# A change to a kernel

A Trainium2 kernel in raw Bass. Each change is traced through the code before it is run; then its result is given, and at the end why.

## The inputs

The reference program's inputs, by name, type and shape:

~~~text
L0_attn_resid_pre: float32 [2, 1024, 256]
L0_attn_W_Q: float32 [16, 256, 128]
L0_attn_W_K: float32 [16, 256, 128]
L0_attn_W_V: float32 [16, 256, 128]
L0_attn_W_O: float32 [16, 128, 256]
L0_attn_b_Q: float32 [16, 128]
L0_attn_b_K: float32 [16, 128]
L0_attn_b_V: float32 [16, 128]
L0_attn_b_O: float32 [256]
L0_ffn_lut: float32 [16]
L0_ffn_gate_idx: int32 [688, 256]
L0_ffn_up_idx: int32 [688, 256]
L0_ffn_down_idx: int32 [256, 688]
L1_attn_W_in: float32 [256, 768]
L1_attn_b_in: float32 [768]
L1_attn_W_out: float32 [256, 256]
L1_attn_b_out: float32 [256]
L1_attn_gamma: float32 [256]
L1_attn_beta: float32 [256]
L1_ffn_w_fc: float32 [640, 256]
L1_ffn_w_proj: float32 [256, 640]
~~~

## The kernel

This version passes the check below. Parts that the changes do not touch are left out, as marked.

~~~python
from contextlib import ExitStack
import concourse.bass as bass
from concourse import mybir
F32 = mybir.dt.float32
F32R = mybir.dt.float32r
I32 = mybir.dt.int32
ALU = mybir.AluOpType
ACT = mybir.ActivationFunctionType
AX = mybir.AxisListType
P = 128
B, S, D = 2, 1024, 256
T = B * S // P
KT = D // P
H, DH = 16, 128
CH = 512
EPS = 1e-5
SCALE = float(DH) ** -0.5
INTER = 688
IT = 6
ISIZE = [115] * 4 + [114] * 2
IOFF = [sum(ISIZE[:i]) for i in range(IT)]
LUT = 16
HID = 640
HT = HID // P
class Unit:
    def __init__(self, h, o):
        self.h, self.o = h, o
        self.batch = o % 2
    def __add__(self, d):
        return Unit(self.h, self.o + d)
    def exists(self):
        return not isinstance(self.h, int) or 0 <= 2 * self.h + self.o < 2 * H
    def count(self, n, k):
        return self.h * (2 * n) + (n * self.o + k)
    def head(self, d=0):
        return self.h + (self.o // 2 + d)
    def has_head(self, d=0):
        return not isinstance(self.h, int) or 0 <= self.head(d) < H
def wait(eng, sem, value):
    if not isinstance(value, int) or value > 0:
        eng.wait_ge(sem, value)
def split_products(pe, out, parts, **flags):
    n = len(parts)
    for i, (whi, wlo, xhi, xlo) in enumerate(parts):
        pe.matmul(out, whi, xhi, start=(i == 0), stop=False, **flags)
        pe.matmul(out, whi, xlo, start=False, stop=False, **flags)
        last = pe.matmul(out, wlo, xhi, start=False, stop=(i == n - 1), **flags)
    return last
def front_block(nc, x, idx, lut, b_o, ident_d, acc, xt_hi, xt_lo, ident):
    G = 4
    TG = T // G
    WG = KT * INTER
    WCOLS = 2 * WG + IT * D
    with ExitStack() as ctx:
        def sb(name, shape, dt=F32):
            return ctx.enter_context(nc.sbuf_tensor(name, shape, dt))
        def pb(name, shape):
            return ctx.enter_context(nc.psum_tensor(name, shape, F32))
        def sem(name):
            return ctx.enter_context(nc.semaphore(name))
# ... lines 61 to 110 left out
        PIECES = [(o + i * n, n) for o, n in ((0, WG // 4), (WG, WG // 4), (2 * WG, IT * D // 4))
                  for i in range(4)]
        def candidate(m, j, cols):
            return cand[:, m % 2, j - 1, 0:cols] if j else chosen[:, m % 3, 0:cols]
        block = ctx.enter_context(nc.Block())
        @block.sync
        def _(sp):
            sp.dma_start(lut_sb[:, :], lut[0, :].partition_broadcast(P)).then_inc(lut_in, 16)
            x_v = x.rearrange("(g t p) d -> g p t d", p=P, t=TG)
            for g in range(G):
                sp.dma_start(acc[:, g * TG:(g + 1) * TG, :], x_v[g]).then_inc(x_in[g], 16)
            sp.dma_start(bo[:, :], b_o[0, :].partition_broadcast(P)).then_inc(bo_in, 16)
# ... lines 123 to 131 left out
            def xt_upper(n):
                g, kt = n // KT, n % KT
                act.wait_ge(xt_tr, n + 1)
                act.activation(xt_hi[:, kt, g * CH:(g + 1) * CH], gate[n % 2][:, :],
                               ACT.Copy).then_inc(xt_hi_done, 1)
            def candidates(m):
                cols = PIECES[m][1]
                act.wait_ge(bits_done, 4 * m + 1)
                if m >= 2:
                    act.wait_ge(sel_done, 7 * (m - 1))
                if m >= 3:
                    act.wait_ge(whi_done, m - 2)
                    act.wait_ge(wlo_done, m - 2)
                for j in range(LUT // 2):
                    act.activation(candidate(m, j, cols), bit[:, m % 2, 0, 0:cols], ACT.Identity,
                                   bias=lut_sb[:, 2 * j:2 * j + 1],
                                   scale=dlut[:, j:j + 1]).then_inc(cand_done, 1)
# ... lines 149 to 190 left out
            def bits(m):
                off, cols = PIECES[m]
                if m % 4 == 0:
                    dve.wait_ge(idx_in[m // 4], 16)
                if m >= 2:
                    dve.wait_ge(cand_done, 8 * (m - 1))
                    dve.wait_ge(sel_done, 7 * (m - 1))
                for b in range(4):
                    dve.tensor_scalar(bit[:, m % 2, b, 0:cols], idx_sb[:, off:off + cols], 1 << b, None,
                                       ALU.bitwise_and).then_inc(bits_done, 1)
# ... lines 201 to 278 left out
            def down_products(c, i):
                m = ISIZE[i]
                pe.wait_ge(hlo_done, c * IT + i + 1)
                for t in range(TG):
                    o = down[:, t, 0:D]
                    hi, lo = ht_hi[0:m, i, t * P:(t + 1) * P], ht_lo[0:m, i, t * P:(t + 1) * P]
                    pe.matmul(o, hi, wd_hi[0:m, i, :], start=(i == 0), stop=False)
                    pe.matmul(o, hi, wd_lo[0:m, i, :], start=False, stop=False)
                    last = pe.matmul(o, lo, wd_hi[0:m, i, :], start=False, stop=(i == IT - 1))
                last.then_inc(down_step, 1)
# ... lines 289 to 305 left out
def heads_block(nc, w_qkv, w_o, tri_d, cos_d, sin_d, rec_rows, acc, xt_hi, xt_lo, ident):
    QT = S // P
    K0, Q0, K1, Q1, V0, V1 = range(6)
    KMAT, QMAT = 0, 1
    MQKV = KT * DH
    RAW = 3 * MQKV + 3
    LAG = 2
    TJ = [0, 1, 2, 3, 4, 6, 8, 10, 12]
    JOBS = [("proj", 1, K0), ("tr", -1, 8), ("tr", -1, 9),
# ... lines 315 to 321 left out
    with ExitStack() as ctx:
        def sb(name, shape, dt=F32):
            return ctx.enter_context(nc.sbuf_tensor(name, shape, dt))
        def sem(name):
            return ctx.enter_context(nc.semaphore(name))
# ... lines 327 to 354 left out
        scores = [ctx.enter_context(nc.psum_tensor(f"a_scores{i}", [P, S], F32)) for i in range(2)]
        banks = [ctx.enter_context(nc.psum_tensor(f"a_bank{i}", [P, CH], F32)) for i in range(4)]
# ... lines 357 to 392 left out
        def place(slot, kind, d, k):
            x = JOBS.index((kind, d, k))
            return banks[(slot.o % 2 * len(JOBS) + x) % 4]
        def take_bank(pe, slot, kind, d, k):
# ... lines 397 to 399 left out
            while True:
                if y < 0:
                    unit, y = unit + -1, y + len(JOBS)
                if isinstance(slot.h, int) and 2 * unit.h + unit.o < -1:
                    break
                kind0, d0, k0 = JOBS[y]
                u = unit + d0
                if u.exists():
                    if kind0 == "proj" and k0 < V0:
                        pe.wait_ge(rot_done, u.count(4, k0 + 1))
                    elif kind0 == "proj":
# ... lines 411 to 424 left out
        def _(sp):
            def load_qkv(n):
                wait(sp, wlo_done, n * 2)
                sp.dma_start(raw[:, :], w_qkv[bass.ds(n, 1), :, :].rearrange("o p c -> p (o c)")
                             ).then_inc(raw_in, 16)
            def load_o(n):
                wait(sp, wolo_done, n)
                sp.dma_start(raw_o[:, :], w_o[bass.ds(n, 1), :, :].rearrange("o p c -> p (o c)")
                             ).then_inc(raw_o_in, 16)
            def spread(u, c):
                sp.wait_ge(rec_done, u.count(2, c + 1))
                sp.dma_start(rec_rows[c, :].rearrange("(t p) -> p t", p=P),
                             rec[:, c, :], allow_slow_non_contiguous=True).then_inc(rec_out, 16)
                sp.wait_ge(rec_out, u.count(32, 16 * c + 16))
                sp.dma_start(rec_bc[:, c, :], rec_rows[c, :].partition_broadcast(P)
                             ).then_inc(rec_in[c], 16)
            def slot(u):
                if (u + -1).exists():
                    spread(u + -1, 1)
                if u.o % 2 and u.has_head(2):
                    load_qkv(u.head(2))
                if not u.exists():
                    return
                if u.o % 2 == 0:
                    load_o(u.head())
                spread(u, 0)
# ... lines 451 to 464 left out
        def _(act):
            def weights_qk_hi(n, used):
                act.wait_ge(raw_in, n * 16 + 16)
                wait(act, proj_done, used)
                act.activation(w_hi[:, 0:2, :, :], raw[:, 0:2 * MQKV].rearrange(
                    "p (m k n) -> p m k n", m=2, k=KT), ACT.Copy).then_inc(whi_done, 1)
            def weights_v_hi(n, used, rotated, vts):
                wait(act, proj_done, used)
                wait(act, rot_done, rotated)
                wait(act, vt_done, vts)
                act.activation(bias[:, :], raw[:, 3 * MQKV:RAW], ACT.Copy)
                act.activation(w_hi[:, 2, :, :], raw[:, 2 * MQKV:3 * MQKV].rearrange(
                    "p (k n) -> p k n", k=KT), ACT.Copy).then_inc(whi_done, 1)
            def slot(u):
                n, v_ = u + 1, u + -1
                def sign(w, j):
                    act.wait_ge(scores_done, w.count(8, j + 1))
                    before = w if j >= 4 else w + -1
                    if before.exists():
                        act.wait_ge(sum_done, w.count(8, j - 3))
                        act.wait_ge(tr_done, before.count(12, TJ[(j - 4) % 8 + 1]))
                    act.activation(g[:, j % 4, 0:(j + 1) * P], scores[j % 2][:, 0:(j + 1) * P],
                                   ACT.Sign).then_inc(sign_done, 1)
                def exp(w, t):
                    act.wait_ge(nmax_done, w.count(8, t + 1))
                    r = e[:, t % 4, 0:(t + 1) * P]
                    act.activation(r, r, ACT.Exp, bias=nmax[:, w.batch, t:t + 1],
                                   scale=1.0).then_inc(exp_done, 1)
                def total(w, t):
                    act.wait_ge(mult_done, w.count(8, t + 1))
                    act.activation(e[:, t % 4, 0:(t + 1) * P], g[:, t % 4, 0:(t + 1) * P], ACT.Abs,
                                   accum_out=den[:, w.batch, t:t + 1]).then_inc(sum_done, 1)
                def qk_upper(m):
                    mat, c = (KMAT, QMAT)[m % 2], m // 2
                    act.wait_ge(rotsum_done, n.count(4, m + 1))
                    if v_.exists():
                        act.wait_ge(scores_done, v_.count(8, 8))
                    act.activation(qk_hi[:, n.batch, mat, c * CH:(c + 1) * CH], rot_a[:, m % 2, :],
                                   ACT.Copy).then_inc(qkhi_done, 1)
                def values_t(c):
                    act.wait_ge(proj_done, n.count(6, V0 + c + 1))
                    act.wait_ge(whi_done, n.head() * 2 + 2)
                    if u.exists():
                        act.wait_ge(vtr_done, u.count(2, c + 1))
                    act.activation(vt[:, c, :], place(u, "proj", 1, V0 + c)[:, :], ACT.Identity,
                                   bias=bias[:, 2:3]).then_inc(vt_done, 1)
                def values(c):
                    act.wait_ge(vtr_done, n.count(2, c + 1))
                    if v_.exists():
                        act.wait_ge(pv_done, v_.count(2, 2))
                    act.activation(v[:, n.batch, 4 * c:4 * c + 4, :],
                                   place(u, "vtr", 1, c)[:, :].rearrange("p (k n) -> p k n", k=4),
                                   ACT.Copy).then_inc(v_done, 1)
                def z_upper(c):
                    act.wait_ge(z_done, v_.count(2, c + 1))
                    w = v_ + -1
                    if w.exists():
                        act.wait_ge(out_done, w.count(4, 2 * c + 2))
                    act.activation(z_hi[:, c * CH:(c + 1) * CH], z[:, c, :], ACT.Copy).then_inc(zhi_done, 1)
                for j in range(QT):
                    if n.exists() and j in (6, 7):
                        values(j - 6)
                    w = u if j >= 1 else v_
# ... lines 528 to 533 left out
                    if w.exists():
                        sign(w, (j + 1) % 8)
                    if n.exists() and 2 <= j <= 5:
                        qk_upper(j - 2)
                    if n.exists() and j in (4, 5):
                        values_t(j - 4)
                    if v_.exists() and j in (1, 5):
                        z_upper(j // 4)
                    if u.exists() and u.o % 2 and j == 1:
                        act.wait_ge(raw_o_in, u.head() * 16 + 16)
                        if (v_ + -1).exists():
                            act.wait_ge(out_done, (v_ + -1).count(4, 4))
                        act.activation(wo_hi[:, :], raw_o[:, :], ACT.Copy).then_inc(wohi_done, 1)
                    if u.exists() and u.o % 2 == 0 and u.has_head(1):
                        if j == 6:
                            weights_qk_hi(u.head(1), n.count(6, 4))
# ... lines 550 to 563 left out
        def _(pool):
            def weights_lo(a, b, done):
                pool.wait_ge(whi_done, done)
                pool.tensor_tensor(w_lo[:, a:b, :, :],
                                   raw[:, a * MQKV:b * MQKV].rearrange("p (m k n) -> p m k n", m=b - a, k=KT),
                                   w_hi[:, a:b, :, :].bitcast(F32), ALU.subtract).then_inc(wlo_done, 1)
            def slot(u):
                n, v_ = u + 1, u + -1
                def mask(w, j):
                    pool.wait_ge(sign_done, w.count(8, j + 1))
                    d = g[:, j % 4, j * P:(j + 1) * P]
                    pool.tensor_tensor(d, d, tri[:, :], ALU.mult).then_inc(mask_done, 1)
                def mult(w, t):
                    pool.wait_ge(exp_done, w.count(8, t + 1))
                    a = g[:, t % 4, 0:(t + 1) * P]
                    pool.tensor_tensor(a, a, e[:, t % 4, 0:(t + 1) * P], ALU.mult).then_inc(mult_done, 1)
                def rotation_sum(m):
                    pool.wait_ge(rot_done, n.count(4, m + 1))
                    pool.tensor_tensor(rot_a[:, m % 2, :], rot_a[:, m % 2, :], rot_b[:, m % 2, :],
                                       ALU.add).then_inc(rotsum_done, 1)
                def qk_lower(m):
                    mat, c = (KMAT, QMAT)[m % 2], m // 2
                    pool.wait_ge(qkhi_done, n.count(4, m + 1))
                    r = slice(c * CH, (c + 1) * CH)
                    pool.tensor_tensor(qk_lo[:, n.batch, mat, r], rot_a[:, m % 2, :],
                                       qk_hi[:, n.batch, mat, r].bitcast(F32),
                                       ALU.subtract).then_inc(qklo_done, 1)
                for j in range(QT):
                    if n.exists() and 3 <= j <= 6:
                        qk_lower(j - 3)
                    w = u if j >= 1 else v_
# ... lines 595 to 597 left out
                    if w.exists():
                        mask(w, (j + 1) % 8)
                    if n.exists() and 1 <= j <= 4:
                        rotation_sum(j - 1)
                    if u.exists() and u.o % 2 and j == 1:
                        pool.wait_ge(wohi_done, u.head() + 1)
                        pool.tensor_tensor(wo_lo[:, :], raw_o[:, :], wo_hi[:, :].bitcast(F32),
                                           ALU.subtract).then_inc(wolo_done, 1)
                    if u.exists() and u.o % 2 == 0 and u.has_head(1):
                        if j == 6:
                            weights_lo(0, 2, u.head(1) * 2 + 1)
# ... lines 609 to 623 left out
        def _(dve):
            def slot(u):
                n, v_ = u + 1, u + -1
                def magnitudes(j):
                    dve.wait_ge(mask_done, u.count(8, j + 1))
                    w = u if j >= 4 else v_
                    if w.exists():
                        dve.wait_ge(sum_done, u.count(8, j - 3))
                    dve.tensor_tensor_reduce(e[:, j % 4, 0:(j + 1) * P], scores[j % 2][:, 0:(j + 1) * P],
                                             g[:, j % 4, 0:(j + 1) * P], SCALE, 0.0, ALU.mult, ALU.max,
                                             top[:, u.batch, j:j + 1]).wait_op(tables_in, 32, "sem-ge").then_inc(max_done, 1)
                    dve.wait_ge(max_done, u.count(8, j + 1))
                    dve.tensor_scalar(nmax[:, u.batch, j:j + 1], top[:, u.batch, j:j + 1], -1.0, None,
                                      ALU.mult).then_inc(nmax_done, 1)
# ... lines 638 to 655 left out
                def weights_t(d, t):
                    w = u + d
                    half, col = t // 4, t % 4 * P
                    for job in range(TJ[t], TJ[t + 1]):
                        a = 4 * (job - TJ[t])
                        b = min(a + 4, t + 1)
                        dve.wait_ge(tr_done, w.count(12, job + 1))
                        if job == TJ[t] and (w + -1).exists():
                            dve.wait_ge(pv_done, (w + -1).count(2, half + 1))
                        src = place(u, "tr", d, job)[:, 0:(b - a) * P].rearrange("p (k n) -> p k n", n=P)
                        dve.tensor_copy(wt[half][:, a:b, col:col + P], src).then_inc(wt_done, 1)
                def reciprocals(w, c):
                    dve.wait_ge(sum_done, w.count(8, 4 * c + 4))
                    dve.tensor_scalar(den_eps[:, c, :], den[:, w.batch, 4 * c:4 * c + 4], 1e-6, None,
                                      ALU.add).then_inc(dene_done, 1)
                    dve.wait_ge(dene_done, w.count(2, c + 1))
                    if (w + -1).exists():
                        dve.wait_ge(rec_in[c], (w + -1).count(16, 16))
                        dve.wait_ge(z_done, (w + -1).count(2, c + 1))
                    dve.reciprocal(rec[:, c, :], den_eps[:, c, :]).then_inc(rec_done, 1)
                def normalise(slot_, d, c):
                    w = u + -1
                    dve.wait_ge(pv_done, w.count(2, c + 1))
                    dve.wait_ge(rec_in[c], w.count(16, 16))
                    if (w + -1).exists():
                        dve.wait_ge(zlo_done, (w + -1).count(2, c + 1))
                    dve.tensor_tensor(z[:, c, :], place(slot_, "pv", d, c)[:, :], rec_bc[:, c, :],
                                      ALU.mult).then_inc(z_done, 1)
                def z_lower(c):
                    dve.wait_ge(zhi_done, v_.count(2, c + 1))
                    r = slice(c * CH, (c + 1) * CH)
                    dve.tensor_tensor(z_lo[:, r], z[:, c, :], z_hi[:, r].bitcast(F32),
                                      ALU.subtract).then_inc(zlo_done, 1)
                def add_out(q):
                    dve.wait_ge(out_done, v_.count(4, q + 1))
                    if (v_ + -1).exists():
                        dve.wait_ge(acc_done, (v_ + -1).count(4, q + 1))
                    t = acc[:, v_.batch * QT + 2 * q:v_.batch * QT + 2 * q + 2, :]
                    dve.tensor_tensor(t, t, place(u, "out", -1, q)[:, :].rearrange("p (t n) -> p t n", t=2),
                                      ALU.add).then_inc(acc_done, 1)
                for j in range(QT):
                    if n.exists() and 1 <= j <= 4:
                        rotate(j - 1)
                    if u.exists():
# ... lines 700 to 703 left out
                    if v_.exists():
# ... lines 705 to 719 left out
                        if j == 7:
                            add_out(3)
                    if u.exists() and j == 6:
                        reciprocals(u, 0)
            dve.wait_ge(tables_in, 32)
# ... lines 725 to 734 left out
        def _(pe):
            def slot(u):
                n, v_ = u + 1, u + -1
                def score(w, j):
                    pe.wait_ge(qklo_done, w.count(4, 2 if j < 4 else 4))
                    if j >= 2 or (w + -1).exists():
                        pe.wait_ge(max_done, w.count(8, j - 1))
                    q = slice(j * P, (j + 1) * P)
                    q_hi, q_lo = qk_hi[:, w.batch, QMAT, q], qk_lo[:, w.batch, QMAT, q]
                    for a in range(0, (j + 1) * P, CH):
                        r = slice(a, min(a + CH, (j + 1) * P))
                        last = split_products(pe, scores[j % 2][:, r],
                                              [(q_hi, q_lo, qk_hi[:, w.batch, KMAT, r],
                                                qk_lo[:, w.batch, KMAT, r])])
                    last.then_inc(scores_done, 1)
                def project(m):
                    mat = (0, 1, 0, 1, 2, 2)[m]
                    c = m % 4 // 2 if m < V0 else m - V0
                    pe.wait_ge(wlo_done, n.head() * 2 + (2 if m >= V0 else 1))
                    bank = take_bank(pe, u, "proj", 1, m)
                    r = slice(n.batch * S + c * CH, n.batch * S + (c + 1) * CH)
                    split_products(pe, bank[:, :],
                                   [(w_hi[:, mat, kt, :], w_lo[:, mat, kt, :], xt_hi[:, kt, r], xt_lo[:, kt, r])
                                    for kt in range(KT)]).then_inc(proj_done, 1)
                def transposes(d, t):
                    pe.wait_ge(mult_done, (u + d).count(8, t + 1))
                    for job in range(TJ[t], TJ[t + 1]):
                        a = 4 * (job - TJ[t])
                        bank = take_bank(pe, u, "tr", d, job)
                        for k in range(a, min(a + 4, t + 1)):
                            last = pe.transpose(bank[:, (k - a) * P:(k - a + 1) * P],
                                                g[:, t % 4, k * P:(k + 1) * P], ident[:, :])
                        last.then_inc(tr_done, 1)
# ... lines 768 to 781 left out
                def values_transpose(c):
                    pe.wait_ge(vt_done, n.count(2, c + 1))
                    bank = take_bank(pe, u, "vtr", 1, c)
                    for k in range(4):
                        last = pe.transpose(bank[:, k * P:(k + 1) * P], vt[:, c, k * P:(k + 1) * P],
                                            ident[:, :])
                    last.then_inc(vtr_done, 1)
                def output(q):
                    pe.wait_ge(zlo_done, v_.count(2, q // 2 + 1))
                    pe.wait_ge(wolo_done, v_.head() + 1)
                    bank = take_bank(pe, u, "out", -1, q)
                    for i in range(2):
                        r = slice((2 * q + i) * P, (2 * q + i + 1) * P)
                        o = bank[:, i * D:(i + 1) * D]
                        pe.matmul(o, z_hi[:, r], wo_hi[:, :], start=True, stop=False)
                        pe.matmul(o, z_hi[:, r], wo_lo[:, :], start=False, stop=False)
                        last = pe.matmul(o, z_lo[:, r], wo_hi[:, :], start=False, stop=True)
                    last.then_inc(out_done, 1)
                for j in range(QT):
                    if n.exists() and j <= 3:
                        project(j)
                    w = u if j < 7 else n
                    if w.exists():
                        score(w, (j + 1) % 8)
                    if v_.exists() and j == 3:
                        value_product(-1, 1, 0)
                    if v_.exists() and j == 4:
                        value_product(-1, 1, 1)
                    if n.exists() and j in (4, 5):
                        project(j)
                    if v_.exists() and j in (6, 7):
                        output(j - 4)
                    d = 0 if j >= LAG else -1
                    if (u + d).exists():
                        transposes(d, (j - LAG) % 8)
                    if v_.exists() and j in (2, 4):
                        output(j // 2 - 1)
                    if n.exists() and j in (5, 6):
                        values_transpose(j - 5)
                    if u.exists() and j == 7:
                        value_product(0, 0, 0)
            slot(Unit(0, -1))
# ... lines 824 to 831 left out
def back_block(nc, w_in_d, b_q_d, b_kv_d, w_out_d, b_out_d, gb_d, w_fc_d, w_proj_d, cos_d, sin_d, out,
               acc, xt_hi, xt_lo, ident):
    G = 4
    TG = T // G
    TB = S // P
    R = D // 4
    NW = HID * D
    with ExitStack() as ctx:
        def sb(name, shape, dt=F32):
            return ctx.enter_context(nc.sbuf_tensor(name, shape, dt))
        def pb(name, shape):
            return ctx.enter_context(nc.psum_tensor(name, shape, F32))
        def sem(name):
            return ctx.enter_context(nc.semaphore(name))
# ... lines 846 to 883 left out
        with nc.sbuf_tensor("b_kv", [P, TB, 2 * D], F32) as kv, \
                nc.sbuf_tensor("b_w_raw", [P, 2, HT * D], F32) as w_raw:
# ... lines 886 to 973 left out
        SMALL = 16 * 7
        @block.scalar
        def _(act):
            def roots(which, g):
                act.wait_ge(var_done, G * which + g + 1)
                s = slice(g * TG, (g + 1) * TG)
                act.activation(std[:, which, s], veps[:, which, s], ACT.Sqrt).then_inc(std_done, 1)
# ... lines 981 to 1010 left out
            def weights_a_hi(b):
                act.wait_ge(wa_done, 2 * (b + 1))
                if b:
                    act.wait_ge(y_done, 4)
                act.activation(w_a_hi[:, :, :], w_a[:, :, :], ACT.Copy).then_inc(wah_done, 1)
# ... lines 1016 to 1026 left out
                    if n >= 2:
                        act.wait_ge(ql_done, n - 1)
                    act.activation(yt[:, half, :], qb[half][:, :], ACT.Identity,
                                   bias=b_q[:, half:half + 1]).then_inc(q_done, 1)
                    act.wait_ge(q_done, n + 1)
                    act.wait_ge(q_proj, KT * (g + 1))
                    act.activation(yt_hi[:, half, g * CH:(g + 1) * CH], yt[:, half, :],
                                   ACT.Copy).then_inc(qh_done, 1)
                if g % 2:
                    act.wait_ge(sq_done, 2 * (g + 1) * TG)
                    wait(act, inv_done, g // 2)
                    act.activation(norms[:, :, :], squares[:, :, :], ACT.Sqrt).then_inc(norms_done, 1)
                if g == 3:
                    weights_a_hi(0)
            def relu(n):
                act.wait_ge(fc_done, n + 1)
                act.wait_ge(wmean_done, 1)
                if n >= 2:
                    act.wait_ge(h_done, n - 1)
                act.activation(r32[:, n % 2, :], fcb[n % 4][:, :], ACT.Relu,
                               scale=wmean[:, 0:1]).then_inc(relu_done, 1)
            def hidden_upper(n):
                act.wait_ge(h_done, n + 1)
                wait(act, y_done, 2 * (n // HT - 1))
                if n == HT:
                    act.wait_ge(a_done, 1)
                act.activation(hts_hi[n // HT % 2][:, n % HT, :], h32[:, n % 2, :], ACT.Copy).then_inc(hh_done, 1)
            relu(0)
            for n in range(G * HT):
                if n + 1 < G * HT:
                    relu(n + 1)
                if n == 2 * HT + 2:
                    weights_a_hi(1)
                hidden_upper(n)
        @block.gpsimd
        def _(pool):
            pool.memset(ones[:, :], 1.0).then_inc(ones_done, 1)
            pool.wait_ge(wih_done, 1)
            pool.tensor_tensor(w_in_lo[:, :, :], w_in[:, :].rearrange("p (k n) -> p k n", k=KT),
                               w_in_hi[:, :, :].bitcast(F32), ALU.subtract).then_inc(wil_done, 1)
            pool.wait_ge(small_in, SMALL)
            for g in range(G):
                t = acc[:, g * TG:(g + 1) * TG, :]
                pool.wait_ge(norm1, g + 1)
                pool.tensor_tensor(t, t, xn[:, g * TG:(g + 1) * TG, :], ALU.add).then_inc(res_done, 1)
                pool.wait_ge(res_done, 2 * g + 1)
                pool.tensor_tensor(t, t, b_out[:, :].unsqueeze(1).to_broadcast([P, TG, D]),
                                   ALU.add).then_inc(res_done, 1)
            for b in range(B):
                pool.wait_ge(sq_done, 2 * TB * (b + 1))
                rotate(pool, 1, rotv, b)
            def gated_lower(b):
                pool.wait_ge(wah_done, b + 1)
                pool.tensor_tensor(w_a_lo[:, :, :], w_a[:, :, :], w_a_hi[:, :, :].bitcast(F32),
                                   ALU.subtract).then_inc(wal_done, 1)
            gated_lower(0)
            pool.wait_ge(tern, 5)
            for n in range(G * HT):
                if n == 2 * HT + 2:
                    gated_lower(1)
                pool.wait_ge(hh_done, n + 1)
                g = n // HT % 2
                pool.tensor_tensor(hts_lo[g][:, n % HT, :], h32[:, n % 2, :],
                                   hts_hi[g][:, n % HT, :].bitcast(F32), ALU.subtract).then_inc(hl_done, 1)
        @block.vector
        def _(dve):
            def statistics(which, g, src):
                ts = range(g * TG, (g + 1) * TG)
                base = 2 * (G * which + g)
                for t in ts:
                    last = dve.bn_stats(stats[:, which, t, :], src[:, t, :])
                last.then_inc(stat, 1)
                dve.wait_ge(stat, base + 1)
                for t in ts:
                    last = dve.bn_aggr(mv[:, which, t, :], stats[:, which, t, :])
                last.then_inc(stat, 1)
                dve.wait_ge(stat, base + 2)
                s = slice(g * TG, (g + 1) * TG)
                dve.tensor_scalar(veps[:, which, s], mv[:, which, s, 1], EPS, None,
                                  ALU.add).then_inc(var_done, 1)
            def normalise(which, g, src, done):
                s = slice(g * TG, (g + 1) * TG)
                dve.wait_ge(std_done, G * which + g + 1)
                dve.reciprocal(rstd[:, which, s], std[:, which, s]).then_inc(rstd_done, 1)
                dve.wait_ge(rstd_done, G * which + g + 1)
                for t in range(g * TG, (g + 1) * TG):
                    last = dve.tensor_scalar(xn[:, t, :], src[:, t, :], mv[:, which, t, 0:1],
                                             rstd[:, which, t:t + 1], ALU.subtract, ALU.mult)
                last.then_inc(done, 1)
            def lower(which, g, kt):
                n = KT * (G * which + g) + kt
                r = slice(g * CH, (g + 1) * CH)
                dve.wait_ge(thi_done, n + 1)
                if which == 0:
                    dve.tensor_tensor(xt_lo[:, kt, r], trb[n % 2][:, :], xt_hi[:, kt, r].bitcast(F32),
                                      ALU.subtract).then_inc(tlo_done, 1)
                else:
                    dve.tensor_tensor(yt_lo[:, kt, r], yt[:, kt, :], yt_hi[:, kt, r].bitcast(F32),
                                      ALU.subtract).then_inc(tlo_done, 1)
            for g in range(G):
                statistics(0, g, acc)
            for g in range(G):
                normalise(0, g, acc, norm1)
            for g in range(G):
                dve.wait_ge(norm1, g + 1)
                statistics(1, g, xn)
                for kt in range(KT):
                    lower(0, g, kt)
            for g in range(G):
                dve.wait_ge(res_done, 2 * g + 1)
                normalise(1, g, xn, norm2)
                if g:
                    for kt in range(KT):
                        lower(1, g - 1, kt)
            for kt in range(KT):
                lower(1, G - 1, kt)
            def ternary_weights():
                dve.wait_ge(wtot_done, 1)
                dve.tensor_scalar(wmean[:, :], small[:, 0:2], 1.0 / NW, 1e-5, ALU.mult,
                                  ALU.max).then_inc(wmean_done, 1)
                dve.wait_ge(wmean_done, 1)
                dve.tensor_scalar(thr[:, :], wmean[:, :], 0.7, None, ALU.mult)
                dve.tensor_scalar(nthr[:, :], wmean[:, :], -0.7, None, ALU.mult).then_inc(tern, 1)
                dve.wait_ge(tern, 1)
                neg = ht_lo[:, :, :].rearrange("p a b -> p (a b)")
                for m in range(2):
                    s = slice(m * HT * D, (m + 1) * HT * D)
                    dve.tensor_scalar(neg[:, s], w_raw[:, m, :], nthr[:, m:m + 1], None,
                                      ALU.is_lt).then_inc(tern, 1)
                    dve.wait_ge(tern, 2 * m + 2)
                    dve.scalar_tensor_tensor(out=w_ter[:, m, :], in0=w_raw[:, m, :], scalar=thr[:, m:m + 1],
                                             in1=neg[:, s].bitcast(F32), op0=ALU.is_gt,
                                             op1=ALU.subtract).then_inc(tern, 1)
            def gated_weights(b):
                dve.wait_ge(a_done, b + 1)
                dve.tensor_scalar(a_col[:, :], small[:, 4 + KT * b:4 + KT * (b + 1)], 0.5, 0.5, ALU.mult,
                                  ALU.add).then_inc(acol_done, 1)
                dve.wait_ge(acol_done, b + 1)
                if b:
                    dve.wait_ge(wal_done, b)
                for half in range(KT):
                    dve.tensor_scalar(w_a[:, half, :], w_out[:, half, :], a_col[:, half:half + 1], None,
                                      ALU.mult).then_inc(wa_done, 1)
            def inverse_norms(b):
                dve.wait_ge(norms_done, b + 1)
                wait(dve, a_done, b)
                dve.tensor_tensor(normp[:, :], norms[:, 0, :], norms[:, 1, :],
                                  ALU.mult).then_inc(inv_done, 1)
                dve.wait_ge(inv_done, 2 * b + 1)
                dve.reciprocal(inv[:, :], normp[:, :]).then_inc(inv_done, 1)
            def products(b):
                dve.wait_ge(rotv, 6 * b + 6)
                dve.wait_ge(rotk, 6 * b + 6)
                dve.tensor_tensor(kvs[b][:, :, 0:D], kvs[b][:, :, 0:D], kvs[b][:, :, D:2 * D],
                                  ALU.mult).then_inc(prod_done, 1)
            dve.wait_ge(small_in, SMALL)
            for g in range(G):
                if g == 2:
                    dve.wait_ge(tr_done, 2 * KT * G)
                    dve.wait_ge(res_done, 2 * G)
                for t in range(g * TG, (g + 1) * TG):
                    dve.wait_ge(kv_proj, t + 1)
                    dve.tensor_tensor(kvs[t // TB][:, t % TB, :], kv_banks[t % 4][:, :], b_kv[:, :],
                                      ALU.add).then_inc(kv_done, 1)
                for half in range(KT):
                    n = KT * g + half
                    dve.wait_ge(qh_done, n + 1)
                    r = slice(g * CH, (g + 1) * CH)
                    dve.tensor_tensor(yt_lo[:, half, r], yt[:, half, :], yt_hi[:, half, r].bitcast(F32),
                                      ALU.subtract).then_inc(ql_done, 1)
                if g == 0:
                    ternary_weights()
                if g % 2:
                    dve.wait_ge(sq_done, 2 * TB * (g // 2 + 1))
                    rotate(dve, 0, rotk, g // 2)
                if g == 1:
                    inverse_norms(0)
                if g == 2:
                    products(0)
            gated_weights(0)
            inverse_norms(1)
            def hidden(n):
                dve.wait_ge(relu_done, n + 1)
                if n >= 2:
                    dve.wait_ge(hl_done, n - 1)
                dve.scalar_tensor_tensor(out=h32[:, n % 2, :], in0=r32[:, n % 2, :],
                                         scalar=wmean[:, 1:2], in1=r32[:, n % 2, :],
                                         op0=ALU.mult, op1=ALU.mult).then_inc(h_done, 1)
            def add_output(n):
                dve.wait_ge(y_done, n + 1)
                dve.wait_ge(res_done, 2 * G)
                t = acc[:, 2 * n:2 * n + 2, :]
                dve.tensor_tensor(t, t, kvb[n % 2][:, :].rearrange("p (t n) -> p t n", t=2),
                                  ALU.add).then_inc(out_done, 1)
            for n in range(G * HT):
                if n == HT:
                    products(1)
                if n == 2 * HT:
                    gated_weights(1)
                hidden(n)
                if n >= HT and n % HT == 1:
                    for k in range(2):
                        add_output(2 * (n // HT - 1) + k)
            for k in range(2):
                add_output(2 * (G - 1) + k)
        @block.tensor
        def _(pe):
            for which, done in ((0, norm1), (1, norm2)):
                for g in range(G):
                    pe.wait_ge(done, g + 1)
                    for kt in range(KT):
                        n = KT * (G * which + g) + kt
                        if n >= 2:
                            pe.wait_ge(tlo_done, n - 1)
                        for t in range(TG):
                            last = pe.transpose(trb[n % 2][:, t * P:(t + 1) * P],
                                                xn[:, g * TG + t, kt * P:(kt + 1) * P], ident[:, :])
                        last.then_inc(tr_done, 1)
            def column_gate(b):
                pe.wait_ge(prod_done, b + 1)
                pe.wait_ge(inv_done, 2 * b + 2)
                if b == 0:
                    pe.wait_ge(wmean_done, 1)
                for half in range(KT):
                    for t in range(TB):
                        last = pe.matmul(small[:, 4 + KT * b + half:5 + KT * b + half],
                                         kvs[b][:, t, half * P:(half + 1) * P], inv[:, t:t + 1],
                                         start=(t == 0), stop=(t == TB - 1))
                last.then_inc(a_done, 1)
            pe.wait_ge(wil_done, 1)
            for g in range(G):
                pe.wait_ge(tlo_done, KT * (G + g + 1))
                for t in range(g * TG, (g + 1) * TG):
                    if t >= 4:
                        pe.wait_ge(kv_done, t - 3)
                    elif t == 2:
                        pe.wait_ge(tlo_done, 2 * KT * G)
                    r = slice(t * P, (t + 1) * P)
                    split_products(pe, kv_banks[t % 4][:, :],
                                   [(yt_hi[:, kt, r], yt_lo[:, kt, r], w_in_hi[:, kt, D:3 * D],
                                     w_in_lo[:, kt, D:3 * D]) for kt in range(KT)]).then_inc(kv_proj, 1)
                for half in range(KT):
                    n = KT * g + half
                    if n >= 2:
                        pe.wait_ge(q_done, n - 1)
                    r, c = slice(g * CH, (g + 1) * CH), slice(half * P, (half + 1) * P)
                    split_products(pe, qb[half][:, :],
                                   [(w_in_hi[:, kt, c], w_in_lo[:, kt, c], yt_hi[:, kt, r], yt_lo[:, kt, r])
                                    for kt in range(KT)]).then_inc(q_proj, 1)
                if g == 0:
                    pe.wait_ge(ones_done, 1)
                    pe.wait_ge(wsum_done, 2)
                    pe.matmul(small[:, 0:2], ones[:, :], wsum[:, :], start=True,
                              stop=True).then_inc(wtot_done, 1)
            w_fc = w_ter[:, 0, :].rearrange("p (k n) -> p k n", k=KT)
            w_proj = w_ter[:, 1, :].rearrange("p (k n) -> p k n", k=HT)
            def hidden(n):
                g, i = n // HT, n % HT
                r = slice(g * CH, (g + 1) * CH)
                if n >= 4:
                    pe.wait_ge(relu_done, n - 3)
                for kt in range(KT):
                    w = w_fc[:, kt, i * P:(i + 1) * P]
                    pe.matmul(fcb[n % 4][:, :], w, xt_hi[:, kt, r], start=(kt == 0), stop=False)
                    last = pe.matmul(fcb[n % 4][:, :], w, xt_lo[:, kt, r], start=False,
                                     stop=(kt == KT - 1))
                last.then_inc(fc_done, 1)
            def outputs(g):
                pe.wait_ge(wal_done, g // 2 + 1)
                pe.wait_ge(ql_done, KT * (g + 1))
                for k in range(2):
                    if g:
                        pe.wait_ge(out_done, 2 * g + k - 1)
                    for i in range(2):
                        t = 2 * k + i
                        o = kvb[k][:, i * D:(i + 1) * D]
                        r = slice(g * CH + t * P, g * CH + (t + 1) * P)
                        for half in range(KT):
                            pe.matmul(o, yt_hi[:, half, r], w_a_hi[:, half, :], start=(half == 0), stop=False)
                            pe.matmul(o, yt_hi[:, half, r], w_a_lo[:, half, :], start=False, stop=False)
                            pe.matmul(o, yt_lo[:, half, r], w_a_hi[:, half, :], start=False, stop=False)
                        if t == 0:
                            pe.wait_ge(hl_done, HT * (g + 1))
                        for j in range(HT):
                            s = slice(t * P, (t + 1) * P)
                            pe.matmul(o, hts_hi[g % 2][:, j, s], w_proj[:, j, :], start=False, stop=False)
                            last = pe.matmul(o, hts_lo[g % 2][:, j, s], w_proj[:, j, :], start=False,
                                             stop=(j == HT - 1))
                    last.then_inc(y_done, 1)
            pe.wait_ge(tern, 5)
            pe.wait_ge(kv_done, T)
            pe.wait_ge(q_done, KT * G)
            column_gate(0)
            for n in range(HT):
                hidden(n)
            for g in range(G):
                if g + 1 < G:
                    for i in range(HT - 1):
                        hidden(HT * (g + 1) + i)
                outputs(g)
                if g + 1 < G:
                    hidden(HT * (g + 1) + HT - 1)
                if g == 0:
                    column_gate(1)
def build(nc, x, w_qkv, w_o, b_o, lut, idx, w_in, b_q, b_kv, w_out, b_out, gb, w_fc, w_proj,
          ident_d, tri_d, cos_t, sin_t, cos_r, sin_r, out):
    rec_rows = nc.dram_tensor("rec_rows", [2, CH], F32, kind="Internal").ap()
    with ExitStack() as ctx:
        def sb(name, shape, dt=F32):
            return ctx.enter_context(nc.sbuf_tensor(name, shape, dt))
        acc = sb("acc", [P, T, D])
        xt_hi = sb("xt_hi", [P, KT, B * S], F32R)
        xt_lo = sb("xt_lo", [P, KT, B * S], F32R)
        ident = sb("ident", [P, P])
        front_block(nc, x, idx, lut, b_o, ident_d, acc, xt_hi, xt_lo, ident)
        heads_block(nc, w_qkv, w_o, tri_d, cos_t, sin_t, rec_rows, acc, xt_hi, xt_lo, ident)
        back_block(nc, w_in, b_q, b_kv, w_out, b_out, gb, w_fc, w_proj, cos_r, sin_r, out,
                   acc, xt_hi, xt_lo, ident)
def kernel(**inputs):
    import numpy as _np
    import concourse.bacc as _bacc
    from concourse import mybir as _mybir
    from concourse.bass_utils import run_bass_kernel_spmd as _run
    f32 = _np.float32
    a = {k: _np.asarray(v) for k, v in inputs.items()}
    def even_odd(w):
        return _np.concatenate([w[..., 0::2], w[..., 1::2]], -1)
    def even_odd_half(w):
        n = w.shape[-1] // 2
        return _np.concatenate([even_odd(w[..., :n]), w[..., n:]], -1)
    def tiles(w):
        return w.reshape(-1, P, w.shape[-1]).transpose(1, 0, 2).reshape(P, -1)
    w3 = _np.stack([even_odd(a["L0_attn_W_K"]), even_odd(a["L0_attn_W_Q"]), a["L0_attn_W_V"]], 1)
    b3 = _np.stack([even_odd(a["L0_attn_b_K"]), even_odd(a["L0_attn_b_Q"]), a["L0_attn_b_V"]], 2)
    w3 = w3.reshape(H, 3, KT, P, DH).transpose(0, 3, 1, 2, 4).reshape(H, P, 3 * KT * DH)
    w_qkv = _np.pad(_np.concatenate([w3, b3], -1), ((0, 1), (0, 0), (0, 0)))
    down = _np.zeros((IT, P, D), a["L0_ffn_down_idx"].dtype)
    for i in range(IT):
        down[i, :ISIZE[i]] = a["L0_ffn_down_idx"].T[IOFF[i]:IOFF[i] + ISIZE[i]]
    idx = _np.concatenate([tiles(a["L0_ffn_gate_idx"].T), tiles(a["L0_ffn_up_idx"].T),
                           down.transpose(1, 0, 2).reshape(P, -1)], 1)
    w_in = a["L1_attn_W_in"]
    w_in = _np.concatenate([even_odd_half(w_in[:, i * D:(i + 1) * D]) for i in range(3)], 1)
    b_in = _np.concatenate([even_odd_half(a["L1_attn_b_in"][i * D:(i + 1) * D]) for i in range(3)])
    w_out = even_odd_half(a["L1_attn_W_out"].T).T
    freq = (f32(1.0) / f32(10000.0) ** (_np.arange(0, DH, 2, dtype=f32) / f32(DH))).astype(f32)
    angle = _np.arange(S, dtype=f32)[:, None] * freq[None, :]
    cos, sin = _np.cos(angle).astype(f32), _np.sin(angle).astype(f32)
    arrays = {
        "x": a["L0_attn_resid_pre"].reshape(B * S, D),
        "w_qkv": w_qkv,
        "w_o": a["L0_attn_W_O"],
        "b_o": a["L0_attn_b_O"].reshape(1, D),
        "lut": a["L0_ffn_lut"].reshape(1, LUT),
        "idx": idx,
        "w_in": tiles(w_in),
        "b_q": b_in[:D].reshape(KT, P).T,
        "b_kv": b_in[D:].reshape(1, 2 * D),
        "w_out": w_out.reshape(KT, P, D).transpose(1, 0, 2),
        "b_out": a["L1_attn_b_out"].reshape(1, D),
        "gb": _np.concatenate([a["L1_attn_gamma"].reshape(KT, P).T, a["L1_attn_beta"].reshape(KT, P).T], 1),
        "w_fc": tiles(a["L1_ffn_w_fc"].T),
        "w_proj": tiles(a["L1_ffn_w_proj"].T),
        "ident": _np.eye(P, dtype=f32),
        "tri": _np.tril(_np.ones((P, P), f32)),
        "cos_t": _np.concatenate([cos.T, cos.T], 0),
        "sin_t": _np.concatenate([sin.T, -sin.T], 0),
        "cos_r": cos.reshape(S // P, P, DH // 2).transpose(1, 0, 2),
        "sin_r": sin.reshape(S // P, P, DH // 2).transpose(1, 0, 2),
    }
    nc = _bacc.Bacc("TRN2", target_bir_lowering=False, num_devices=1)
    args = []
    arrays = {"in_" + name: _np.ascontiguousarray(v) for name, v in arrays.items()}
    for name, v in arrays.items():
        args.append(nc.dram_tensor(name, v.shape, _mybir.dt.from_np(v.dtype), kind="ExternalInput").ap())
    out = nc.dram_tensor("out", (B * S, D), F32, kind="ExternalOutput").ap()
    build(nc, *args, out)
    r = _run(nc, [arrays], core_ids=[0])
    return r.results[0]["out"].reshape(B, S, D)
~~~

## The check

Each version is built for the chip and then run in the instruction-level simulator with its race detector on. The run must end, and the outputs must be finite and agree with the reference within bounds. A version can fail by a data race, a semaphore race, a deadlock, NaN or inf, wrong values, a read of memory that it has not written, or a refusal by the build. The simulator fills memory that was never written with NaN and refuses most reads of bytes that still belong to an earlier tile.

## Change 1, to the kernel above

~~~diff
--- before.py
+++ after.py
@@ -1224,7 +1224,7 @@
                 if n == 2 * HT:
                     gated_weights(1)
                 hidden(n)
-                if n >= HT and n % HT == 1:
+                if n >= HT and n % HT == HT - 1:
                     for k in range(2):
                         add_output(2 * (n // HT - 1) + k)
             for k in range(2):
@@ -1316,16 +1316,15 @@
             pe.wait_ge(tern, 5)
             pe.wait_ge(kv_done, T)
             pe.wait_ge(q_done, KT * G)
+            for n in range(4):
+                hidden(n)
             column_gate(0)
-            for n in range(HT):
-                hidden(n)
+            hidden(4)
             for g in range(G):
                 if g + 1 < G:
-                    for i in range(HT - 1):
+                    for i in range(HT):
                         hidden(HT * (g + 1) + i)
                 outputs(g)
-                if g + 1 < G:
-                    hidden(HT * (g + 1) + HT - 1)
                 if g == 0:
                     column_gate(1)
 def build(nc, x, w_qkv, w_o, b_o, lut, idx, w_in, b_q, b_kv, w_out, b_out, gb, w_fc, w_proj,
~~~

### Trace

1. The diff, in order.
   - DVE main loop: the `add_output` pair moves from `n % HT == 1` to `n % HT == HT - 1`. It touches `y_done`, `out_done`, `kvb` and `acc`.
   - PE prologue: `hidden(0..3)` now precede `column_gate(0)`, then comes `hidden(4)`. These touch `fcb[0..3]`, `small`, `fc_done` and `a_done`.
   - PE group loop: all five hidden tiles of the next group precede `outputs(g)`, and the trailing `hidden` is gone.

2. Coverage. HT = 5 and G = 4, so n runs 0..19. PE order is now h0-h3, gate0, h4, h5-h9, out0, gate1, h10-h14, out1, h15-h19, out2, out3, each tile once. `add_output` indices are 0,1 at n=9, 2,3 at n=14, 4,5 at n=19, and 6,7 in the tail. Eight increments of `out_done` arrive in the same order as before.

3. Can the prologue hang? `hidden` waits on `relu_done` only for `n >= 4`, so h0-h3 issue freely. gate0 needs `prod_done` 1, `inv_done` 2 and `wmean_done` 1, which DVE supplies from its g loop without any fc result. ACT's `weights_a_hi(0)` waits for `wa_done` 2, hence `a_done` 1 from gate0, and `relu(0)` follows it. h4 then waits for `relu_done` 1, and gate0 is already issued ahead of it. No cycle here.

4. Do the early tiles read unready data? `pe.wait_ge(tern, 5)` still precedes them; tern totals 1 + 2·2 = 5, the last increment sitting on the second `w_ter` half. `xt_hi` and `xt_lo` are covered by the earlier `tlo_done` wait of 2·(4+3+1) = 16, since every `lower` follows its `thi_done`.

5. Do they overwrite live PSUM? The bank declarations are left out. `kv_done` 16, `q_done` 8 and `tlo_done` 16 all still precede h0, covering `kv_banks`, `qb` and `trb`. Could `small` share a bank with `fcb`? gate1 already ran beside ACT's relu reads of `fcb` in the passing order. The Trainium skill (PSUM page) says that two engines on one bank and quadrant collide, which speaks for separate banks.

6. Do writes that gate0 used to precede now escape it? `relu(0)` stays behind `weights_a_hi(0)`. DVE `hidden(0)` stays behind `gated_weights(0)`, which waits for `a_done` 1. Pool's tiles stay behind `gated_lower(0)`. `inverse_norms(1)` waits for `a_done` 1 before rewriting `inv`. All closed without relying on fc order.

7. First group. h9 waits for `relu_done` 6. ACT runs relu(5), then upper(4), then relu(6); relu(5) needs `fc_done` 6 and `h_done` 4, both reachable. out0 needs `wal_done` 1, `ql_done` 2 and `hl_done` 5, with no `out_done` wait. DVE at n=9 computes hidden(9) before waiting for `y_done` 1. out0 needs nothing beyond h4's lower part, so it completes and DVE continues. gate1 needs `prod_done` 2 (DVE n=5) and `inv_done` 4; DVE n=10 then gets `a_done` 2.

8. Middle group. h14 waits for `relu_done` 11. relu(10) needs `h_done` 9 and follows upper(8), ahead of upper(10)'s wait for `y_done` 2. out1 waits for `out_done` 1 and 2, given at n=9, and `hl_done` 10. ACT at n=12 has issued relu(13), then waits for `wa_done` 4 and `y_done` 4. h14 needs only relu(10), so does out1 sit behind this stall? It does not; `y_done` reaches 4 and `wah_done` 2 releases Pool.

9. Last groups. h19 needs `relu_done` 16; relu(15) needs `h_done` 14 and precedes DVE's n=14 adds in need. upper(15) waits for `y_done` 4, already met. out2 waits for `out_done` 3 and 4, from n=14, `wal_done` 2 and `hl_done` 15. DVE n=19 performs hidden(19) before awaiting `y_done` 5. out3 waits for `out_done` 5,6 and `hl_done` 20, and the tail adds follow. The chain drains.

10. Reuse. `hidden(n)` waits for relu(n-4), the previous reader of its `fcb` slot. outputs(g) half k waits for 2g+k-1, exactly the count after add_output(2(g-1)+k), the previous reader of `kvb[k]`. `hts` slots are still protected by `2 * (n // HT - 1)`: upper(10) waits for 2, upper(15) for 4. Retiming the adds changes none of these values, and `acc` updates keep `res_done` 8.

11. Weighing. The riskiest new access is h0-h3 writing `fcb` before gate0; the `kv_done`, `q_done`, `tern` and `tlo_done` waits close it as far as the printed lines show. The late adds form no cycle, because each out(g) depends only on tiles DVE has already processed. The forecast is a pass, with a small remainder for the unprinted bank aliases.

Verdict before the run: it passes the check (chance of passing: 91 in 100).

### Result

The version passed the check.

## Why change 1 passed

A near version deadlocked:

~~~text
DeadlockException: Deadlock detected!
simulate(): machine quiescent with 18 timeline(s) still parked — deadlock:
  Core 0: PE waits for ACT, ACT waits for DVE, DVE waits for PE.
  The program has branches, so an instruction said to be still to come may never run.
  Core 0: PE is stuck at I-5902 (Matmult, kernel.py:1290): b_relu_done (Sem209) is 0 and must be >= 1. ACT I-5023 (Activation, kernel.py:1046) would add 
~~~

From that version to this one:

~~~diff
--- before.py
+++ after.py
@@ -1317,7 +1317,8 @@
             pe.wait_ge(kv_done, T)
             pe.wait_ge(q_done, KT * G)
-            for n in range(HT):
+            for n in range(4):
                 hidden(n)
             column_gate(0)
+            hidden(4)
             for g in range(G):
                 if g + 1 < G:
~~~

The fragile place is the PE prologue. `hidden(n)` waits for `relu_done` n - 3 once n >= 4, so `hidden(4)` needs `relu_done` 1. ACT issues `relu(0)` only after `weights_a_hi(0)`, which waits for `wa_done` 2. DVE makes that count in `gated_weights(0)`, behind `dve.wait_ge(a_done, b + 1)`, and `a_done` 1 comes from PE's `column_gate(0)`.

The near version ran `for n in range(HT)` before the gate. `hidden(4)` then held the PE queue ahead of the only producer of `a_done`. The message says this: "PE waits for ACT, ACT waits for DVE, DVE waits for PE", with `b_relu_done` 0 where >= 1 is needed. It does not name `wa_done` or `a_done`, but the code gives no other likely links.

This version stops at `range(4)`, one tile per `fcb[n % 4]` buffer and none with a `relu_done` wait, then issues `column_gate(0)`, then `hidden(4)`. The deciding rule comes from the code: a wait on PE's stream must not precede the PE instruction its producer depends on.

The later moves hold too. `outputs(g)` waits for at most `out_done` 2g, which DVE reaches at n = 5g + 4, after needing only PE work (hidden tiles, gates and `outputs(g - 1)`) that is issued before `outputs(g)`.

The trace in hindsight. The forecast was right. Step 3 decided it: it followed `weights_a_hi(0)`, `wa_done` 2, `a_done` 1 and `relu(0)`, and noted that `hidden(4)` waits for `relu_done` 1 with the gate already issued. That is the cycle on which the near version stopped. The recount agrees: 20 hidden tiles, eight `add_output` calls, `relu_done` 6, 11 and 16 for tiles 9, 14 and 19, and `out_done` 1,2, 3,4 and 5,6 for groups 1 to 3. Step 5 rested on left-out bank declarations and inferred separate banks for `small` and `fcb`; the run showed no conflict in the simulator, while a run on the chip is not run.

To carry over. When matmuls are hoisted above a step on the same PE stream, take each one with a buffer-reuse wait and follow its producer through the other engines; if that chain needs the step just passed over, the hoist must stop before that matmul, as long as that wait and the other engines' order stay as they are.
